# Patch embedding, selective-scan block and routed eight-expert feed-forward layer

A Trainium2 kernel in raw Bass, and a series of changes to it. Each change is traced through the code, then its result is given.

The kernel embeds patches and text into `hT`, normalises, runs a convolution and a selective scan, gates and projects the result, then routes tokens to eight experts. Each engine runs its own list of stages, and `fence` closes a stage: four engines drain, each adds one to `stage_done[k]`, and each waits for four. Inside a stage most loops go over 16 batches, or over scan tiles, with most buffers in pairs chosen by parity, and counted semaphores order every writer and reader. The scan covers two token ranges, with 32 tiles in the first and 128 in the second; `head` for tile `k` stands after `tail` for tile `k - 2`, and `until` waits for a named step of a given tile. The scan buffers are cut from the one array `work`; `s_a`, `s_L`, `s_w` and `s_c` are pairs, while `s_mask` and `s_u` are single.

## The inputs

The reference program's inputs, by name, type and shape:

~~~text
x: float32 [16, 3, 176, 208]
txt: float32 [16, 128, 128]
L0_tok_W: float32 [128, 768]
L0_tok_b: float32 [128]
L0_tok_cls_token: float32 [1, 1, 128]
L0_tok_pos_emb: float32 [1, 144, 1]
L0_attn_in_w: float32 [512, 128]
L0_attn_in_b: float32 [512]
L0_attn_conv_w: float32 [256, 1, 4]
L0_attn_conv_b: float32 [256]
L0_attn_xp_w: float32 [288, 256]
L0_attn_xp_b: float32 [288]
L0_attn_dt_w: float32 [256, 256]
L0_attn_dt_b: float32 [256]
L0_attn_A_log: float32 [256, 16]
L0_attn_D_skip: float32 [256]
L0_attn_out_w: float32 [128, 256]
L0_attn_out_b: float32 [128]
L0_attn_ln_g: float32 [128]
L0_attn_ln_b: float32 [128]
L0_ffn_Wr: float32 [128, 8]
L0_ffn_W1: float32 [8, 128, 512]
L0_ffn_b1: float32 [8, 512]
L0_ffn_W2: float32 [8, 512, 128]
L0_ffn_b2: float32 [8, 128]
~~~

## The kernel

This version passes the check below. Parts that the changes do not touch are left out, as marked.

~~~python
from contextlib import ExitStack
import concourse.bass as bass
from concourse import mybir
ALU = mybir.AluOpType
ACT = mybir.ActivationFunctionType
AX = mybir.AxisListType
F32 = mybir.dt.float32
BF16 = mybir.dt.bfloat16
I32 = mybir.dt.int32
P = 128
B = 16
NPATCH = 143
TI = NPATCH + 1
T = TI + 128
KT = 6
NH = 2
NS = 16
KC = 4
E = 8
FT = 4
CAP = 1024
CHUNK = 512
LOG_FLOOR = -13.815510557964274
LOG_EPS_HALF = 9.210340371976184
SERIES_BELOW = 1.0 / 128
NBITS = 30
RANGES = [(0, 64, 8), (64, T - 64, 2)]
V_INB, V_CB, V_DTIN, V_DTB, V_D, V_OUTB, V_LNG, V_LNB, V_EPS, V_LE, V_B1 = 0, 4, 6, 8, 10, 12, 13, 14, 15, 16, 17
V_B2 = V_B1 + E * FT
NV = V_B2 + E
def each_batch(eng, body):
    body(0, 0, True)
    body(1, 1, True)
    with eng.Fori(1, B // 2) as i:
        for s in range(2):
            body(i * 2 + s, s, False)
def skewed(eng, head, tail):
    head(0, 0, True)
    head(1, 1, True)
    tail(0, 0, True)
    head(2, 0, False)
    tail(1, 1, True)
    with eng.Fori(1, B // 2 - 1) as i:
        for s in range(2):
            head(i * 2 + s + 1, 1 - s, False)
# ... lines 46 to 49 left out
def nothing(*_):
    pass
def build_program(nc, patches, txt, tokw, tok_rows, tok_cols, vecs, inw, convw, xpw, xpb, dtw, alog, outw, wr,
                  w1, w2, ident_c, sel_c, group_c, below_c, mean_c, bits_i, bits_f, out):
    h_save = nc.dram_tensor("h_save", [P, B, T], F32, kind="Internal").ap()
    with ExitStack() as ctx:
        def sb(name, shape, dt=F32):
            return ctx.enter_context(nc.sbuf_tensor(name, shape, dt))
        def sem(name):
            return ctx.enter_context(nc.semaphore(name))
        bank = [ctx.enter_context(nc.psum_tensor(f"bank{i}", [P, 512], F32)) for i in range(8)]
        WORK = 10952
# ... lines 62 to 66 left out
        bc = sb("bc", [96, B, T], BF16)
        vec = sb("vec", [P, NV])
        hvec = sb("hvec", [P, NV])
        ident = sb("ident", [P, P])
        sel = sb("sel", [96, 32, P], BF16)
        meanm = sb("meanm", [P, P])
        diag = sb("diag", [P, NH, KC, P])
        diagD = sb("diagD", [P, NH, P])
        xpb_s = sb("xpb_s", [32, 1])
        inw_s = sb("inw_s", [P, 2 * NH * P])
        xpw_s = sb("xpw_s", [P, NH, 32 + NH * P])
        dtw_s = sb("dtw_s", [P, NH, NH * P])
        outw_s = sb("outw_s", [P, NH, P])
        convw_s = sb("convw_s", [P, NH * KC])
        negA = sb("negA", [P, NH, NS])
        wr_s = sb("wr_s", [P, E])
        def view(arr, off, *shape, rows=P, dtype=F32):
            size = 1
            for d in shape:
                size *= d
            v = arr[0:rows, off:off + (size if dtype != BF16 else size // 2)]
            if dtype != F32:
                v = v.bitcast(dtype)
            names = "abcd"[:len(shape)]
            return v if len(shape) == 1 else v.rearrange(
                f"p ({' '.join(names)}) -> p {' '.join(names)}", **dict(zip(names, shape)))
        hT = view(work, 0, B, T)
        oT = dt[:, :, :, :].rearrange("p b h t -> p (b h t)")[:, 0:B * T].rearrange("p (b t) -> p b t", b=B)
        class Scratch:
            def __init__(self, off=B * T):
                self.off = off
            def take(self, *shape, **kw):
                size = 1
                for d in shape:
                    size *= d
                v = view(work, self.off, *shape, **kw)
                self.off += size if kw.get("dtype") != BF16 else size // 2
                assert self.off <= WORK, self.off
                return v
            def two(self, *shape, **kw):
                return [self.take(*shape, **kw) for _ in range(2)]
        def row(arr, b):
            return arr[:, bass.ds(b, 1), :].rearrange("p o t -> p (o t)")
        def both(arr, b):
            return arr[:, bass.ds(b, 1), :, :].rearrange("p o h t -> p (o h) t")
        stage_done = [sem(f"stage{k}_done") for k in range(9)]
        def fence(eng, k):
            eng.drain().then_inc(stage_done[k], 1)
            eng.wait_ge(stage_done[k], 4)
        passed = sem("passed")
        def apart(eng):
            eng.sem_inc(passed, 1)
        block = ctx.enter_context(nc.Block())
        consts_in, late_in, text_in, tok_mm, tok_ev = (
            sem(n) for n in ("consts_in", "late_in", "text_in", "tok_mm", "tok_ev"))
        pat_in = [sem(f"pat_in{s}") for s in range(2)]
        m = Scratch()
        pat = m.two(KT, TI)
        tokw_s = m.take(KT, P)
        tokr_s = m.take(P, rows=3)
        tokc_s = m.take(TI, rows=3)
        EARLY = [(vec[:, :], vecs), (tokw_s, tokw), (tokr_s, tok_rows), (tokc_s, tok_cols), (meanm[:, :], mean_c)]
        LATE = [(ident[:, :], ident_c), (inw_s[:, :], inw), (convw_s[:, :], convw), (xpw_s[:, :, :], xpw),
                (xpb_s[:, :], xpb), (dtw_s[:, :, :], dtw), (negA[:, :, :], alog), (outw_s[:, :, :], outw),
                (wr_s[:, :], wr), (sel[:, :, :], sel_c)]
        def tok_sync(sp):
            for dst, src in EARLY:
                sp.dma_start(dst, src).then_inc(consts_in, 16)
            def load(b, s, first):
                if not first:
                    sp.wait_ge(tok_mm, b - 1)
                sp.dma_start(pat[s], patches[bass.ds(b, 1)].rearrange("o p k n -> (o p) k n")).then_inc(pat_in[s], 16)
            each_batch(sp, load)
        def tok_pool(pool):
            pool.dma_start(hT[:, :, TI:T], txt).then_inc(text_in, 16)
            for dst, src in LATE:
                pool.dma_start(dst, src).then_inc(late_in, 16)
        def tok_pe(pe):
            pe.wait_ge(consts_in, 16 * len(EARLY))
            def tok(b, s, first):
                if not first:
                    pe.wait_ge(tok_ev, b - 1)
                nc.tensor.matmul(bank[s][:, 0:TI], tokr_s, tokc_s, start=True, stop=False)
                pe.wait_ge(pat_in[s], (b - s) * 8 + 16)
                for k in range(KT):
                    mm = nc.tensor.matmul(bank[s][:, 0:TI], tokw_s[:, k, :], pat[s][:, k, :], start=False,
                                          stop=(k == KT - 1))
                mm.then_inc(tok_mm, 1)
            each_batch(pe, tok)
        def tok_act(act):
            def evict(b, s, first):
                act.wait_ge(tok_mm, b + 1)
                nc.scalar.copy(row(hT, b)[:, 0:TI], bank[s][:, 0:TI]).then_inc(tok_ev, 1)
            each_batch(act, evict)
            act.wait_ge(text_in, 16)
        m = Scratch()
        ln_sq, ln_log, ln_rs = m.two(T), m.two(T), m.two(T)
        class LayerNorm:
            def __init__(self, name, src, dst):
                self.src, self.dst = src, dst
                self.mean, self.cent, self.sq, self.var, self.log, self.rstd, self.out = (
                    sem(f"{name}_{n}") for n in ("mean", "cent", "sq", "var", "log", "rstd", "out"))
            def pe(self, pe):
                def mean(b, s, first):
                    if not first:
                        pe.wait_ge(self.cent, b - 1)
                    nc.tensor.matmul(bank[s][:, 0:T], meanm[:, :], row(self.src, b), start=True,
                                     stop=True).then_inc(self.mean, 1)
                def var(b, s, first):
                    pe.wait_ge(self.sq, b + 1)
                    if not first:
                        pe.wait_ge(self.log, b - 1)
                    nc.tensor.matmul(bank[2 + s][:, 0:T], meanm[:, :], ln_sq[s], start=True,
                                     stop=True).then_inc(self.var, 1)
# ... lines 181 to 183 left out
                def square(b, s, first):
                    act.wait_ge(self.cent, b + 1)
                    if not first:
                        act.wait_ge(self.var, b - 1)
                    nc.scalar.activation(ln_sq[s], row(self.dst, b), ACT.Square).then_inc(self.sq, 1)
                def rstd(b, s, first):
                    act.wait_ge(self.var, b + 1)
                    nc.scalar.activation(ln_log[s], bank[2 + s][:, 0:T], ACT.Ln,
                                         bias=vec[:, V_EPS:V_EPS + 1]).then_inc(self.log, 1)
                    act.wait_ge(self.log, b + 1)
                    if not first:
                        act.wait_ge(self.out, b - 1)
                    nc.scalar.activation(ln_rs[s], ln_log[s], ACT.Exp, scale=-0.5).then_inc(self.rstd, 1)
                skewed(act, square, rstd)
            def dve(self, dve, finish=None):
                def center(b, s, first):
                    dve.wait_ge(self.mean, b + 1)
                    nc.vector.tensor_tensor(row(self.dst, b), row(self.src, b), bank[s][:, 0:T],
                                            ALU.subtract).then_inc(self.cent, 1)
                def scale(b, s, first):
                    dve.wait_ge(self.rstd, b + 1)
                    nc.vector.tensor_tensor(row(self.dst, b), row(self.dst, b), ln_rs[s],
                                            ALU.mult).then_inc(self.out, 1)
                    if finish:
                        finish(b, s, first)
                skewed(dve, center, scale)
        ln_in = LayerNorm("ln_in", hT, xn)
        in_mm, in_ev, conv_mm, conv_th, conv_half, conv_out = (
            sem(n) for n in ("in_mm", "in_ev", "conv_mm", "conv_th", "conv_half", "conv_out"))
        negA_exp, setup_ok, h_saved = sem("negA_exp"), sem("setup_ok"), sem("h_saved")
        m = Scratch()
        xpad, cth, chalf = m.two(NH, T + KC - 1), m.two(NH, T), m.two(NH, T)
        def conv_setup_dve(dve):
            dve.wait_ge(late_in, 16 * len(LATE))
            dve.wait_ge(consts_in, 16 * len(EARLY))
            for h in range(NH):
                for k in range(KC):
# ... lines 221 to 228 left out
        SETUP = NH * (KC + 2) + 2
        def conv_pe(pe):
            pe.wait_ge(setup_ok, SETUP)
            def inproj(b, s, first):
                if not first:
                    pe.wait_ge(in_ev, b - 1)
                for h in range(NH):
                    mm = nc.tensor.matmul(bank[4 * s + h][:, 0:T], inw_s[:, h * P:(h + 1) * P], row(xn, b),
                                          start=True, stop=True)
                mm.then_inc(in_mm, 1)
# ... lines 239 to 248 left out
        def conv_act(act):
            act.wait_ge(late_in, 16 * len(LATE))
            nc.scalar.activation(negA[:, :, :], negA[:, :, :], ACT.Exp).then_inc(negA_exp, 1)
            act.wait_ge(setup_ok, SETUP)
            def evict(b, s, first):
                act.wait_ge(in_mm, b + 1)
                if not first:
                    act.wait_ge(conv_mm, b - 1)
                for h in range(NH):
                    a = nc.scalar.activation(xpad[s][:, h, KC - 1:], bank[4 * s + h][:, 0:T], ACT.Identity,
                                             bias=vec[:, V_INB + h:V_INB + h + 1])
                a.then_inc(in_ev, 1)
            def gate(b, s, first):
                act.wait_ge(conv_mm, b + 1)
                if not first:
                    act.wait_ge(conv_out, b - 1)
                for h in range(NH):
                    a = nc.scalar.activation(cth[s][:, h, :], bank[4 * s + 2 + h][:, 0:T], ACT.Tanh, scale=0.5,
                                             bias=hvec[:, V_CB + h:V_CB + h + 1])
                a.then_inc(conv_th, 1)
                for h in range(NH):
                    a = nc.scalar.activation(chalf[s][:, h, :], bank[4 * s + 2 + h][:, 0:T], ACT.Identity, scale=0.5,
                                             bias=hvec[:, V_CB + h:V_CB + h + 1])
                a.then_inc(conv_half, 1)
            skewed(act, evict, gate)
        def conv_dve(dve):
            def silu(b, s, first):
                dve.wait_ge(conv_th, b + 1)
                dve.wait_ge(conv_half, b + 1)
                nc.vector.scalar_tensor_tensor(both(xs, b), cth[s], 1.0, chalf[s], ALU.add,
                                               ALU.mult).then_inc(conv_out, 1)
            each_batch(dve, silu)
        (xp_mm, dtin_ev, bcf_ev, dt_mm, dt_abs, dt_exp, dt_log, dt_relu, dt_ser, dt_mask, dt_sel, dt_ok, dtx_ok,
         bc_cp, bc_sub, bz) = (sem(n) for n in (
             "xp_mm", "dtin_ev", "bcf_ev", "dt_mm", "dt_abs", "dt_exp", "dt_log", "dt_relu", "dt_ser", "dt_mask",
             "dt_sel", "dt_ok", "dtx_ok", "bc_cp", "bc_sub", "bz"))
        m = Scratch()
        dtin, dexp, dlog, drel = m.two(NH, T), m.two(NH, T), m.two(NH, T), m.two(NH, T)
        dser, dmask = m.take(NH, T), m.take(NH, T, dtype=I32)
        bcf, bcr = m.two(T, rows=32), m.take(T, rows=32)
        bcq = m.take(T, rows=32, dtype=BF16)
        def steps_pe(pe):
            def xproj(b, s, first):
                if not first:
                    pe.wait_ge(bcf_ev, b - 1)
                    pe.wait_ge(dtin_ev, b - 1)
                for k in range(NH):
                    nc.tensor.matmul(bank[3 * s][0:32, 0:T], xpw_s[:, k, 0:32], both(xs, b)[:, k, :],
                                     start=(k == 0), stop=(k == NH - 1))
                for h in range(NH):
                    for k in range(NH):
                        mm = nc.tensor.matmul(bank[3 * s + 1 + h][:, 0:T], xpw_s[:, k, 32 + h * P:32 + (h + 1) * P],
                                              both(xs, b)[:, k, :], start=(k == 0), stop=(k == NH - 1))
                mm.then_inc(xp_mm, 1)
            def steps(b, s, first):
                pe.wait_ge(dtin_ev, b + 1)
                if not (isinstance(b, int) and b == 0):
                    pe.wait_ge(dt_relu, b)
                for h in range(NH):
                    for k in range(NH):
                        mm = nc.tensor.matmul(bank[6 + h][:, 0:T], dtw_s[:, k, h * P:(h + 1) * P],
                                              dtin[s][:, k, :], start=(k == 0), stop=(k == NH - 1))
                mm.then_inc(dt_mm, 1)
            skewed(pe, xproj, steps)
        def steps_act(act):
            nc.scalar.preload_act_table_set("natural_log_exp_and_others")
            def evict(b, s, first):
                act.wait_ge(xp_mm, b + 1)
                if not first:
                    act.wait_ge(dt_mm, b - 1)
                for h in range(NH):
                    a = nc.scalar.activation(dtin[s][:, h, :], bank[3 * s + 1 + h][:, 0:T], ACT.Identity,
                                             bias=vec[:, V_DTIN + h:V_DTIN + h + 1])
                a.then_inc(dtin_ev, 1)
                if not first:
                    act.wait_ge(bc_sub, 2 * b - 2)
                nc.scalar.activation(bcf[s], bank[3 * s][0:32, 0:T], ACT.Identity, bias=xpb_s[:, :]).then_inc(bcf_ev, 1)
            def softplus(b, s, first):
                act.wait_ge(dt_mm, b + 1)
                if not first:
                    act.wait_ge(dt_sel, b - 1)
                    act.wait_ge(dt_ok, b - 1)
                for h in range(NH):
                    a = nc.scalar.activation(dexp[s][:, h, :], bank[6 + h][:, 0:T], ACT.Abs,
                                             bias=vec[:, V_DTB + h:V_DTB + h + 1])
                a.then_inc(dt_abs, 1)
                act.wait_ge(dt_abs, b + 1)
                nc.scalar.activation(dexp[s], dexp[s], ACT.Exp, scale=-1.0).then_inc(dt_exp, 1)
                act.wait_ge(dt_exp, b + 1)
                nc.scalar.activation(dlog[s], dexp[s], ACT.Ln, bias=1.0).then_inc(dt_log, 1)
            skewed(act, evict, softplus)
        def steps_dve(dve):
            def one(b, s, first):
                dve.wait_ge(dt_abs, b + 1)
                for h in range(NH):
                    a = nc.vector.tensor_scalar(drel[s][:, h, :], bank[6 + h][:, 0:T],
                                                vec[:, V_DTB + h:V_DTB + h + 1], 0.0, ALU.add, ALU.max)
                a.then_inc(dt_relu, 1)
                dve.wait_ge(dt_exp, b + 1)
                nc.vector.tensor_scalar(dser, dexp[s], 1.0 / 3, -0.5, ALU.mult, ALU.add).then_inc(dt_ser, 1)
                nc.vector.tensor_scalar(dmask, dexp[s], SERIES_BELOW, None, ALU.is_lt).then_inc(dt_mask, 1)
                dve.wait_ge(dt_ser, 3 * b + 1)
                nc.vector.tensor_tensor(dser, dser, dexp[s], ALU.mult).then_inc(dt_ser, 1)
                dve.wait_ge(dt_ser, 3 * b + 2)
                nc.vector.scalar_tensor_tensor(dser, dser, 1.0, dexp[s], ALU.add, ALU.mult).then_inc(dt_ser, 1)
                dve.wait_ge(dt_ser, 3 * b + 3)
                dve.wait_ge(dt_mask, b + 1)
                dve.wait_ge(dt_log, b + 1)
                apart(dve)
                nc.vector.copy_predicated(dlog[s], dmask, dser).then_inc(dt_sel, 1)
                dve.wait_ge(dt_sel, b + 1)
                nc.vector.tensor_tensor(both(dt, b), dlog[s], drel[s], ALU.add).then_inc(dt_ok, 1)
            each_batch(dve, one)
        def steps_pool(pool):
            def one(b, s, first):
                pool.wait_ge(bcf_ev, b + 1)
                apart(pool)
                nc.gpsimd.tensor_copy(row(bc, b)[0:32, :], bcf[s]).then_inc(bc_cp, 1)
                pool.wait_ge(bc_cp, 3 * b + 1)
                apart(pool)
                nc.gpsimd.tensor_tensor(bcr, bcf[s], row(bc, b)[0:32, :], ALU.subtract).then_inc(bc_sub, 1)
                pool.wait_ge(bc_sub, 2 * b + 1)
                apart(pool)
                nc.gpsimd.tensor_copy(bcq, bcr).then_inc(bc_cp, 1)
                pool.wait_ge(bc_cp, 3 * b + 2)
                apart(pool)
                nc.gpsimd.tensor_copy(row(bc, b)[32:64, :], bcq).then_inc(bc_cp, 1)
                nc.gpsimd.tensor_tensor(row(bc, b)[64:96, :], bcr, bcq, ALU.subtract).then_inc(bc_sub, 1)
                pool.wait_ge(bc_cp, 3 * b + 3)
                pool.wait_ge(bc_sub, 2 * b + 2)
                pool.wait_ge(dt_ok, b + 1)
                apart(pool)
                nc.gpsimd.tensor_tensor(both(dtx, b), both(dt, b), both(xs, b), ALU.mult).then_inc(dtx_ok, 1)
            each_batch(pool, one)
        TILE = max(NH * g * (1 + tl) for _, tl, g in RANGES)
        m = Scratch(0)
        s_mask, s_u = m.take(TILE), m.take(TILE)
        s_a, s_L, s_w = m.two(TILE), m.two(TILE), m.two(TILE)
        s_c = m.two(512)
        carryL, carryH = m.take(NS, B * NH), m.take(NS, B * NH)
        S = {n: sem(f"scan_{n}") for n in ("bmm", "cmm", "ccopy", "clip", "logsum", "logtail", "decay", "gate", "src",
                                           "inp", "state", "tail", "out", "ymm")}
        s_zero, s_pads, s_yD, s_yev = sem("scan_zero"), sem("scan_pads"), sem("scan_yD"), sem("scan_yev")
        def scan_starts(eng, *names):
            for n in names:
                eng.sem_inc(S[n], 2)
        def until(eng, name, k):
            eng.wait_ge(S[name], k + 3)
        class Tile:
            def __init__(self, r, g, n, s):
                self.t0, self.tl, self.gb = RANGES[r]
                self.first = r == 0
                self.k = sum(B // gb * NS for _, _, gb in RANGES[:r]) + g * NS + n
                self.g, self.n, self.s = g, n, s
                self.segs = self.gb * NH
            def flat(self, buf):
                return buf[:, 0:self.segs * (1 + self.tl)]
            def seg(self, buf):
                return self.flat(buf).rearrange("p (s t) -> p s t", s=self.segs)
            def body(self, buf):
                return self.seg(buf)[:, :, 1:]
            def body_bh(self, buf):
                return self.seg(buf).rearrange("p (b h) t -> p b h t", h=NH)[:, :, :, 1:]
            def array(self, arr):
                return arr[:, bass.ds(self.g * self.gb, self.gb), :, self.t0:self.t0 + self.tl]
            def rows_bc(self):
                return bc[:, bass.ds(self.g * self.gb, self.gb), self.t0:self.t0 + self.tl]
            def per_token(self, ap):
                return ap[:, 0:self.gb * self.tl].rearrange("p (b o t) -> p b o t", b=self.gb, o=1).to_broadcast(
                    [P, self.gb, NH, self.tl])
            def carry(self, arr):
                return arr[:, bass.ds(self.n, 1), bass.ds(self.g * self.segs, self.segs)].rearrange("p o s -> p (o s)")
        def one_range(eng, r, before_group, head, tail, after_group):
            with eng.Fori(0, B // RANGES[r][2]) as g:
                before_group(r, g)
                head(Tile(r, g, 0, 0))
                with eng.Fori(0, NS // 2 - 1) as i:
                    for s in range(2):
                        head(Tile(r, g, i * 2 + s + 1, 1 - s))
                        tail(Tile(r, g, i * 2 + s, s))
                head(Tile(r, g, NS - 1, 1))
                tail(Tile(r, g, NS - 2, 0))
                tail(Tile(r, g, NS - 1, 1))
                after_group(r, g)
        def tiles(eng, before_group, head, tail, after_group):
            for r in range(len(RANGES)):
                one_range(eng, r, before_group, head, tail, after_group)
        def group_number(r, g):
            return sum(B // gb for _, _, gb in RANGES[:r]) + g
        def scan_pe(pe):
# ... lines 439 to 450 left out
            def spread(x):
                n = x.gb * x.tl
                until(pe, "src", x.k - 2)
                nc.tensor.matmul(bank[x.s][:, 0:n], sel[:, bass.ds(x.n, 1), :].rearrange("p o m -> p (o m)"),
                                 x.rows_bc(), start=True, stop=True).then_inc(S["bmm"], 1)
                until(pe, "ccopy", x.k - 2)
                nc.tensor.matmul(bank[2 + x.s][:, 0:n],
                                 sel[:, bass.ds(x.n + NS, 1), :].rearrange("p o m -> p (o m)"),
                                 x.rows_bc(), start=True, stop=True).then_inc(S["cmm"], 1)
            def add_y(x):
                until(pe, "out", x.k)
                for j in range(2):
                    half = x.segs // 2
                    mm = nc.tensor.matmul(bank[4 + j][:, 0:half * x.tl], ident[:, :],
                                          x.body(s_w[x.s])[:, j * half:(j + 1) * half, :], start=False,
                                          stop=False, skip_group_check=True)
                mm.then_inc(S["ymm"], 1)
            tiles(pe, start_y, spread, add_y, nothing)
        def scan_act(act):
            scan_starts(act, "ccopy", "decay", "gate")
            act.sem_inc(s_yev, 1)
            act.wait_ge(h_saved, 16)
            def head(x):
                until(act, "clip", x.k)
                until(act, "state", x.k - 2)
                nc.scalar.activation(x.body(s_a[x.s]), x.body(s_u), ACT.Exp).then_inc(S["decay"], 1)
                until(act, "cmm", x.k)
                until(act, "out", x.k - 2)
                nc.scalar.copy(s_c[x.s][:, 0:x.gb * x.tl], bank[2 + x.s][:, 0:x.gb * x.tl]).then_inc(S["ccopy"], 1)
                until(act, "logtail" if x.first else "logsum", x.k)
                nc.scalar.activation(x.flat(s_L[x.s]), x.flat(s_L[x.s]), ACT.Tanh, scale=0.5,
                                     bias=vec[:, V_LE:V_LE + 1]).then_inc(S["gate"], 1)
            def end(r, g):
                t0, tl, gb = RANGES[r]
                until(act, "ymm", Tile(r, g, NS - 1, 1).k)
                half = gb // 2
                for j in range(2):
                    a = nc.scalar.copy(xs[:, bass.ds(g * gb + j * half, half), :, t0:t0 + tl],
                                       bank[4 + j][:, 0:half * NH * tl].rearrange("p (b h t) -> p b h t", b=half, h=NH))
                a.then_inc(s_yev, 1)
            tiles(act, nothing, head, nothing, end)
        def scan_dve(dve):
            scan_starts(dve, "clip", "logsum", "src", "inp", "state", "tail", "logtail")
            dve.wait_ge(h_saved, 16)
            def range_setup(r):
                t = Tile(r, 0, 0, 0)
                nc.vector.memset(t.flat(s_mask), 1.0).then_inc(s_zero, 1)
                dve.wait_ge(s_zero, 7 * r + 1)
                for buf in (s_mask, *s_a, s_u, *s_w):
                    nc.vector.memset(t.seg(buf)[:, :, 0:1], 0.0).then_inc(s_zero, 1)
                dve.wait_ge(s_zero, 7 * r + 7)
            def head(x):
                until(dve, "decay", x.k - 1)
                until(dve, "logsum", x.k - 1)
                if not x.first:
                    nc.vector.tensor_copy(x.seg(s_u)[:, :, 0:1], x.carry(carryL).rearrange(
                        "p (s o) -> p s o", o=1)).then_inc(s_pads, 1)
                for h in range(NH):
                    a = nc.vector.tensor_scalar(x.body_bh(s_u)[:, :, h, :], x.array(dt)[:, :, h, :],
                                                negA[:, h, bass.ds(x.n, 1)], LOG_FLOOR, ALU.mult, ALU.max)
                a.then_inc(S["clip"], 1)
                until(dve, "bmm", x.k)
                until(dve, "ymm", x.k - 2)
                nc.vector.tensor_tensor(x.body_bh(s_w[x.s]), x.array(dtx), x.per_token(bank[x.s]),
                                        ALU.mult).then_inc(S["src"], 1)
                if not x.first:
                    nc.vector.tensor_copy(x.seg(s_w[x.s])[:, :, 0:1], x.carry(carryH).rearrange(
                        "p (s o) -> p s o", o=1)).then_inc(s_pads, 1)
                    dve.wait_ge(s_pads, 2 * (x.k - NS * (B // RANGES[0][2])) + 2)
                until(dve, "clip", x.k)
                until(dve, "inp", x.k - 2)
                nc.vector.tensor_tensor_scan(x.flat(s_L[x.s]), x.flat(s_mask), x.flat(s_u), 0.0, ALU.mult,
                                             ALU.add).then_inc(S["logsum"], 1)
                if x.first:
                    until(dve, "logsum", x.k)
                    nc.vector.tensor_copy(x.carry(carryL), x.seg(s_L[x.s])[:, :, x.tl:].rearrange(
                        "p s o -> p (s o)")).then_inc(S["logtail"], 1)
            def tail(x):
                until(dve, "gate", x.k)
                until(dve, "src", x.k)
                nc.vector.scalar_tensor_tensor(x.body(s_w[x.s]), x.body(s_L[x.s]), 1.0, x.body(s_w[x.s]), ALU.add,
                                               ALU.mult).then_inc(S["inp"], 1)
                until(dve, "decay", x.k)
                until(dve, "inp", x.k)
                nc.vector.tensor_tensor_scan(x.flat(s_w[x.s]), x.flat(s_a[x.s]), x.flat(s_w[x.s]), 0.0, ALU.mult,
                                             ALU.add).then_inc(S["state"], 1)
                if x.first:
                    until(dve, "state", x.k)
                    nc.vector.tensor_copy(x.carry(carryH), x.seg(s_w[x.s])[:, :, x.tl:].rearrange(
                        "p s o -> p (s o)")).then_inc(S["tail"], 1)
            for r in range(len(RANGES)):
                if r:
                    until(dve, "ymm", Tile(r, 0, 0, 0).k - 1)
                range_setup(r)
                one_range(dve, r, nothing, head, tail, nothing)
        def scan_pool(pool):
            scan_starts(pool, "out")
            def times_c(x):
                until(pool, "tail" if x.first else "state", x.k)
                until(pool, "ccopy", x.k)
                apart(pool)
                nc.gpsimd.tensor_tensor(x.body_bh(s_w[x.s]), x.body_bh(s_w[x.s]), x.per_token(s_c[x.s]),
                                        ALU.mult).then_inc(S["out"], 1)
            tiles(pool, nothing, nothing, times_c, nothing)
        z_mm, z_th, z_half, z_silu, yz_ok, o_mm, o_ok, h_back = (
            sem(n) for n in ("z_mm", "z_th", "z_half", "z_silu", "yz_ok", "o_mm", "o_ok", "h_back"))
        m = Scratch()
        zth, zhalf = m.two(NH, T), m.two(NH, T)
        def gate_pe(pe):
            def z(b, s, first):
                if not first:
                    pe.wait_ge(z_half, b - 1)
                for h in range(NH):
                    mm = nc.tensor.matmul(bank[2 * s + h][:, 0:T], inw_s[:, (NH + h) * P:(NH + h + 1) * P],
                                          row(xn, b), start=True, stop=True)
                mm.then_inc(z_mm, 1)
            def outproj(b, s, first):
                pe.wait_ge(yz_ok, b + 1)
                if not first:
                    pe.wait_ge(o_ok, b - 1)
                for k in range(NH):
                    mm = nc.tensor.matmul(bank[4 + s][:, 0:T], outw_s[:, k, :], both(dtx, b)[:, k, :],
                                          start=(k == 0), stop=(k == NH - 1))
                mm.then_inc(o_mm, 1)
# ... lines 575 to 590 left out
            def silu(b, s, first):
                dve.wait_ge(z_th, b + 1)
                dve.wait_ge(z_half, b + 1)
                nc.vector.scalar_tensor_tensor(both(dtx, b), zth[s], 1.0, zhalf[s], ALU.add,
                                               ALU.mult).then_inc(z_silu, 1)
                dve.wait_ge(z_silu, b + 1)
                nc.vector.tensor_tensor(both(dtx, b), both(dtx, b), both(xs, b), ALU.mult).then_inc(yz_ok, 1)
            def residual(b, s, first):
                dve.wait_ge(o_mm, b + 1)
                nc.vector.scalar_tensor_tensor(row(oT, b), bank[4 + s][:, 0:T], vec[:, V_OUTB:V_OUTB + 1],
                                               row(xn, b), ALU.add, ALU.add).then_inc(o_ok, 1)
            skewed(dve, silu, residual)
        ln_blk = LayerNorm("ln_blk", oT, oT)
        aff_ok, h2_ok = sem("aff_ok"), sem("h2_ok")
        def block_dve(dve):
            def add(b, s, first):
                dve.wait_ge(ln_blk.out, b + 1)
                nc.vector.tensor_scalar(row(oT, b), row(oT, b), vec[:, V_LNG:V_LNG + 1], vec[:, V_LNB:V_LNB + 1],
                                        ALU.mult, ALU.add).then_inc(aff_ok, 1)
                dve.wait_ge(aff_ok, b + 1)
                nc.vector.tensor_tensor(row(hT, b), row(hT, b), row(oT, b), ALU.add).then_inc(h2_ok, 1)
            dve.wait_ge(h_back, 16)
            ln_blk.dve(dve, finish=add)
# ... lines 614 to 617 left out
        lg_mm, lg_ev, lg_moved, rt_in, rt_pe, rt_dve, rt_act, rt_cand, wt_moved, w_in = (
            sem(n) for n in ("lg_mm", "lg_ev", "lg_moved", "rt_in", "rt_pe", "rt_dve", "rt_act", "rt_cand", "wt_moved",
                             "w_in"))
        lg = view(bigy, 0, B, T, rows=E)
# ... lines 622 to 633 left out
        C_MAX, C_NEG, C_SUM, C_INV, C_THR, C_CNT, C_ADD, C_CAND, C_GT, C_EQ, C_PRI, C_NEED = range(12)
        def col(c):
            return sm[:, c:c + 1]
        def coli(c):
            return smi[:, c:c + 1]
        def logits_pe(pe):
            def one(b, s, first):
                if not first:
                    pe.wait_ge(lg_ev, b - 1)
                nc.tensor.matmul(bank[s][0:E, 0:T], wr_s[:, :], row(xn, b), start=True, stop=True).then_inc(lg_mm, 1)
            each_batch(pe, one)
        def logits_act(act):
            def one(b, s, first):
                act.wait_ge(lg_mm, b + 1)
                nc.scalar.copy(row(lg, b), bank[s][0:E, 0:T]).then_inc(lg_ev, 1)
            each_batch(act, one)
        def route_sync(sp):
            sp.wait_ge(lg_ev, B)
            for e in range(E):
                sp.dma_start(lgr[e * B:(e + 1) * B, :], lg[e:e + 1, :, :]).then_inc(lg_moved, 16)
            sp.wait_ge(rt_dve, R_WEIGHTS)
            for e in range(E):
                sp.dma_start(wrow[NS + e:NS + e + 1, :].rearrange("e (b t) -> e b t", b=B),
                             pick[e * B:(e + 1) * B, :]).then_inc(wt_moved, 16)
        R_BITS = 8
        R_WEIGHTS = R_BITS + 3 * NBITS + 11
        def route_pe(pe):
            n = [0]
            def mm(out_, lhsT, rhs, ve, ac=0):
                pe.wait_ge(rt_dve, ve)
                if ac:
                    pe.wait_ge(rt_act, ac)
                n[0] += 1
                nc.tensor.matmul(out_, lhsT, rhs, start=True, stop=True).then_inc(rt_pe, 1)
# ... lines 668 to 678 left out
        def route_act(act):
            act.wait_ge(rt_dve, 5)
            nc.scalar.activation(prob, lgr, ACT.Exp, bias=col(C_NEG), accum_out=col(C_SUM)).then_inc(rt_act, 1)
        def route_dve(dve):
            n = [0]
            def did(ins):
                n[0] += 1
                ins.then_inc(rt_dve, 1)
                dve.wait_ge(rt_dve, n[0])
# ... lines 688 to 739 left out
        M = {n: sem(f"moe_{n}") for n in ("hid", "gelu", "out", "wmm", "oev", "scaled", "added")}
        stored = sem("stored")
        hflat = work[:, 0:B * T]
        xflat = xn[:, :, :].rearrange("p b t -> p (b t)")
        def experts(eng, before, head, tail, after):
            def chunk(c, n):
                before(c, n)
                head(c, n, 0, 0)
                for e in range(E):
                    if e + 1 < E:
                        head(c, n, e + 1, (e + 1) % 2)
                    tail(c, n, e, e % 2)
                after(c, n)
            with eng.Fori(0, B * T // CHUNK) as c:
                chunk(c, CHUNK)
            chunk(B * T // CHUNK, B * T % CHUNK)
        def tokens(arr, c, n):
            return arr[:, bass.ds(c * CHUNK, n)]
        def moe_pe(pe):
            pe.wait_ge(w_in, 32)
            def hidden(c, n, e, s):
                k = c * E + e
                for f in range(FT):
                    pe.wait_ge(M["gelu"], k * FT + (f + 1))
                    nc.tensor.matmul(bank[f][:, 0:n], w1_s[:, bass.ds(e, 1), f * P:(f + 1) * P].rearrange(
                        "p o m -> p (o m)"), tokens(xflat, c, n), start=True, stop=True).then_inc(M["hid"], 1)
            def outputs(c, n, e, s):
# ... lines 767 to 775 left out
                mm.then_inc(M["out"], 1)
            pe.sem_inc(M["out"], 2)
            experts(pe, nothing, hidden, outputs, nothing)
        def moe_act(act):
            act.sem_inc(M["gelu"], FT)
            act.sem_inc(M["oev"], 2)
            def gelu(c, n, e, s):
                k = c * E + e
                act.wait_ge(M["out"], k + 1)
                for f in range(FT):
                    act.wait_ge(M["hid"], k * FT + (f + 1))
                    nc.scalar.activation(hid[s][:, f, 0:n], bank[f][:, 0:n], ACT.Gelu,
                                         bias=vec[:, bass.ds(e * FT + (V_B1 + f), 1)]).then_inc(M["gelu"], 1)
            def evict(c, n, e, s):
                k = c * E + e
                act.wait_ge(M["out"], k + 3)
                act.wait_ge(M["added"], k + 1)
                nc.scalar.activation(part[s][:, 0:n], bank[4 + s][:, 0:n], ACT.Identity,
                                     bias=vec[:, bass.ds(e + V_B2, 1)]).then_inc(M["oev"], 1)
            experts(act, nothing, gelu, evict, nothing)
        def moe_dve(dve):
            dve.sem_inc(M["scaled"], 2)
            dve.sem_inc(M["added"], 2)
            def add(c, n, e, s):
                k = c * E + e
# ... lines 801 to 809 left out
        def moe_sync(sp):
            def store(c, n):
                sp.wait_ge(M["added"], c * E + (E + 2))
                sp.dma_start(out[:, bass.ds(c * CHUNK, n)], tokens(hflat, c, n)).then_inc(stored, 16)
            with sp.Fori(0, B * T // CHUNK) as c:
                store(c, CHUNK)
            store(B * T // CHUNK, B * T % CHUNK)
            sp.wait_ge(stored, 16 * (B * T // CHUNK + 1))
# ... lines 818 to 832 left out
        def _(pe):
            for k, stage in enumerate((tok_pe, ln_in.pe, conv_pe, steps_pe, scan_pe, gate_pe, ln_blk.pe, ln_moe.pe)):
                stage(pe)
                fence(pe, k)
            logits_pe(pe)
            route_pe(pe)
            fence(pe, 8)
            moe_pe(pe)
        @block.scalar
        def _(act):
            for k, stage in enumerate((tok_act, ln_in.act, conv_act, steps_act, scan_act, gate_act, ln_blk.act,
                                       ln_moe.act)):
                stage(act)
                fence(act, k)
            logits_act(act)
            route_act(act)
            fence(act, 8)
            moe_act(act)
        @block.vector
        def _(dve):
            for k, stage in enumerate((nothing, ln_in.dve, lambda e: (conv_setup_dve(e), conv_dve(e)), steps_dve,
                                       scan_dve, gate_dve, block_dve, ln_moe.dve)):
                stage(dve)
                fence(dve, k)
            route_dve(dve)
            fence(dve, 8)
            moe_dve(dve)
        @block.gpsimd
        def _(pool):
            for k, stage in enumerate((tok_pool, nothing, nothing, steps_pool, lambda e: (e.wait_ge(h_saved, 16), scan_pool(e)),
                                       nothing, nothing, nothing, nothing)):
                stage(pool)
                fence(pool, k)
def kernel(x, txt, L0_tok_W, L0_tok_b, L0_tok_cls_token, L0_tok_pos_emb, L0_attn_in_w, L0_attn_in_b, L0_attn_conv_w,
           L0_attn_conv_b, L0_attn_xp_w, L0_attn_xp_b, L0_attn_dt_w, L0_attn_dt_b, L0_attn_A_log, L0_attn_D_skip,
# ... lines 868 to 874 left out
    def cols(v):
        return np.asarray(v).reshape(-1, P).T
    def halves(w):
        w = np.asarray(w)
        return w.reshape(-1, P, w.shape[1]).transpose(1, 0, 2)
    def const(v):
        return np.full((P, 1), v, f32)
# ... lines 882 to 894 left out
    arrays = {
# ... lines 896 to 919 left out
        "bits_i": np.tile(bits, (P, 1)),
        "bits_f": np.tile(bits.astype(f32), (P, 1)),
# ... lines 922 to 924 left out
    for name, a in arrays.items():
        ins[name + "_in"] = np.ascontiguousarray(a)
        aps[name] = nc.dram_tensor(name + "_in", a.shape, mybir.dt.from_np(a.dtype), kind="ExternalInput").ap()
    out = nc.dram_tensor("out", (P, B * T), F32, kind="ExternalOutput").ap()
# ... lines 929 to 932 left out
~~~

## The check

Each version is built for the chip and then run in the instruction-level simulator with its race detector on. The run must end, and the outputs must be finite and agree with the reference within bounds. A version can fail by a data race (a PSUM bank conflict among them), a semaphore race, a deadlock, NaN or inf, wrong values, a read of memory that it has not written, or a refusal by the build. The simulator fills memory that was never written with NaN and refuses most reads of bytes that still belong to an earlier tile.

## Change 1, to the kernel above

~~~diff
--- before.py
+++ after.py
@@ -113,9 +113,8 @@
         def fence(eng, k):
             eng.drain().then_inc(stage_done[k], 1)
             eng.wait_ge(stage_done[k], 4)
-        passed = sem("passed")
         def apart(eng):
-            eng.sem_inc(passed, 1)
+            eng.wait_ge(late_in, 16 * len(LATE))
         block = ctx.enter_context(nc.Block())
         consts_in, late_in, text_in, tok_mm, tok_ev = (
             sem(n) for n in ("consts_in", "late_in", "text_in", "tok_mm", "tok_ev"))
~~~

The change drops the `passed` semaphore and makes `apart` wait for `late_in` to reach `16 * len(LATE)` instead of incrementing `passed`. Two things are to be checked: whether `late_in` reaches that count before `steps_dve`, `steps_pool` and `scan_pool` call `apart` and stays there, and whether each instruction after `apart` still starts only after the waits written before it are met.

`LATE` has ten entries and `tok_pool` adds 16 to `late_in` for each, so the target is 160. In stage 2 `conv_act` begins with `act.wait_ge(late_in, 16 * len(LATE))`, ahead of the scalar engine's `fence(act, 2)`. That fence needs `stage_done[2]` at 4, one from each of four engines, so the vector and GpSimd engines leave stage 2 only after `late_in` has reached 160. `steps_dve` and `steps_pool` are stage 3 and `scan_pool` is stage 4. A `wait_ge` does not lower a count, so every new wait finds 160.

In `steps_dve` the stream still reads `dt_ser`, `dt_mask`, `dt_log`, then the met wait, then `nc.vector.copy_predicated`. In `times_c` it reads `tail` or `state`, `ccopy`, the met wait, then the multiply. The Trainium skill's page "PSUM — Partial Sum Buffer" calls the VectorE and GpSimdE queues strict FIFO, so nothing passes an unmet wait. What ordered these instructions was the waits in front of `apart`, and all of them remain.

Verdict: it passes the check.

Result: the version passed the check.

## Change 2, to the kernel above

~~~diff
--- before.py
+++ after.py
@@ -518,7 +518,6 @@
                         "p (s o) -> p s o", o=1)).then_inc(s_pads, 1)
                     dve.wait_ge(s_pads, 2 * (x.k - NS * (B // RANGES[0][2])) + 2)
                 until(dve, "clip", x.k)
-                until(dve, "inp", x.k - 2)
                 nc.vector.tensor_tensor_scan(x.flat(s_L[x.s]), x.flat(s_mask), x.flat(s_u), 0.0, ALU.mult,
                                              ALU.add).then_inc(S["logsum"], 1)
                 if x.first:
~~~

The change removes the wait on `inp` for tile `x.k - 2` that preceded the log-sum scan in `head` of `scan_dve`. Two things are to be checked: whether the `tail` read of `s_L[x.s]` for tile `x.k - 2` is finished before the scan overwrites that buffer, and whether the remaining waits order the Tanh of `scan_act` on `s_L[x.s]` before that overwrite.

`s_L[x.s]` is chosen by tile parity, so the scan of tile `k` overwrites what tile `k - 2` left. The vector engine runs `head(0)`, `head(1)`, `tail(0)`, `head(2)`, `tail(1)`, so `tail` for `k - 2` stands before `head` for `k`; at a group's end both remaining tails run before the next group's `head`. In that `tail`, `nc.vector.scalar_tensor_tensor` reads `x.body(s_L[x.s])` and increments `inp`. Before its own scan, the same `tail` executes `until(dve, "inp", x.k)`, which waits for `inp` at `(k - 2) + 3`. The removed line asked for that same count later on the same engine, so the read is finished.

The Tanh rewrites `s_L` in place and increments `gate`. `tail` for `k - 2` begins with `until(dve, "gate", x.k)`, so the vector engine has seen that Tanh end. In the first range the Tanh itself waits for `logtail`, which follows the carry copy out of `s_L`, so that reader is covered through `gate` too.

Verdict: it passes the check.

Result: the version passed the check.

## Change 3, on top of change 2

~~~diff
--- before.py
+++ after.py
@@ -501,7 +501,6 @@
                 dve.wait_ge(s_zero, 7 * r + 7)
             def head(x):
                 until(dve, "decay", x.k - 1)
-                until(dve, "logsum", x.k - 1)
                 if not x.first:
                     nc.vector.tensor_copy(x.seg(s_u)[:, :, 0:1], x.carry(carryL).rearrange(
                         "p (s o) -> p s o", o=1)).then_inc(s_pads, 1)
~~~

The change removes the wait on `logsum` for tile `x.k - 1` at the top of `head` in `scan_dve`, where the `inp` wait before the log-sum scan is already gone. Two things are to be checked: whether the scan of tile `x.k - 1` has finished reading `s_u` before `head` rewrites it in either range, and whether `s_L[x.s]` is free when the next scan writes it.

`s_u` is one buffer for every tile. The log-sum scan in `head` reads it whole as `x.flat(s_u)`, and its end is marked by `logsum`. In the first range `head` continues with `until(dve, "logsum", x.k)` for the carry copy, so there the scan is finished before the next `head`. In the second range, which starts at `k = 32`, `x.first` is false and that line is skipped. `head` for tile 33 then follows with only `until(dve, "decay", x.k - 1)`. That counts the Exp of tile 32, which needs `clip` of 32 and `state` of 30, both reachable without the scan of tile 32.

For `s_L[x.s]`, `tail` of tile `k - 2` has already waited for that tile's `gate` and `inp`, so this buffer is free.

The break is the copy into `x.seg(s_u)[:, :, 0:1]` in `head` of tile 33, ahead of the `clip` writes. The Trainium skill's page "VectorE: DVE Perf Modes" says an operation that is not held starts earlier, so queue order does not prove the scan's reads are over: this write races with them.

Verdict: it fails with a data race.

Result: the version failed with a data race.

~~~text
RaceCondition: Single-core race (core 0)
WRITE(work) without proper synchronization with prior op READ(work) which is DVE instruction #466, but this WRITE is only synchronized with DVE instructions through #465.
Prior Instruction I-3081 : DVE TensorScalarPtr wait:S[scan_clip]>=R[DVE_tmp_3059] out=[dt.float32@work_set+4160:[[10952, 128], [1, 836]]] in=[dt.float32@work_set:[[10952, 128], [1, 836]], 0, dt.float32@work_set+1040:[[10952, 128], [1, 836]]] op0=AluOpType.mult reverse0=False op1=AluOpType.add reverse1=False apply_transpose=False is_tensor_scalar_addr=False is_scalar_tensor_tensor=True is_tensor_tensor_scan=True negate_second_output=False  update:S[scan_logsum]++1
[cut]
~~~

## Change 4, to the kernel above

~~~diff
--- before.py
+++ after.py
@@ -303,6 +303,7 @@
             def steps(b, s, first):
                 pe.wait_ge(dtin_ev, b + 1)
                 if not (isinstance(b, int) and b == 0):
+                    pe.wait_ge(dt_abs, b)
                     pe.wait_ge(dt_relu, b)
                 for h in range(NH):
                     for k in range(NH):
@@ -501,7 +502,6 @@
                 dve.wait_ge(s_zero, 7 * r + 7)
             def head(x):
                 until(dve, "decay", x.k - 1)
-                until(dve, "logsum", x.k - 1)
                 if not x.first:
                     nc.vector.tensor_copy(x.seg(s_u)[:, :, 0:1], x.carry(carryL).rearrange(
                         "p (s o) -> p s o", o=1)).then_inc(s_pads, 1)
~~~

The change adds a wait on `dt_abs` in `steps` of `steps_pe` and removes the `logsum` wait for tile `x.k - 1` from `head` in `scan_dve`. Two things are to be checked: whether `dt_abs` reaches `b` without depending on the matmuls that now wait for it, and whether the previous scan has finished reading `s_u` before `head` overwrites it in both ranges.

`dt_abs` gets one increment per batch from the Abs in `softplus`. In `steps_dve` the operations that lead to `dt_relu` for batch `b - 1` stand behind `dve.wait_ge(dt_abs, b + 1)` evaluated for that batch, a count of `b`. So `dt_relu` at `b`, which `steps` already awaited, implies `dt_abs` at `b`. The new wait adds no dependency, and its matmuls for batch `b` are not needed to meet it.

`s_u` is single, and the log-sum scan reads all of `x.flat(s_u)` before adding to `logsum`. In the first range `until(dve, "logsum", x.k)` before the carry copy still makes the engine wait for that scan. In the second range, from `k = 32`, the branch is skipped. The `inp` wait for `x.k - 2` sits before the scan and covers older work. `head` for tile 33 meets `decay` of tile 32, whose Exp depends on `clip` of 32 and `state` of 30, not on the scan of 32. Its first write, the copy into `x.seg(s_u)[:, :, 0:1]`, is therefore unordered against the scan still reading `s_u`; being behind it on the queue is not completion.

Verdict: it fails with a data race.

Result: the version failed with a data race.

~~~text
RaceCondition: Single-core race (core 0)
WRITE(work) without proper synchronization with prior op READ(work) which is DVE instruction #466, but this WRITE is only synchronized with DVE instructions through #465.
Prior Instruction I-3091 : DVE TensorScalarPtr wait:S[scan_inp]>=R[DVE_tmp_3071] out=[dt.float32@work_set+4160:[[10952, 128], [1, 836]]] in=[dt.float32@work_set:[[10952, 128], [1, 836]], 0, dt.float32@work_set+1040:[[10952, 128], [1, 836]]] op0=AluOpType.mult reverse0=False op1=AluOpType.add reverse1=False apply_transpose=False is_tensor_scalar_addr=False is_scalar_tensor_tensor=True is_tensor_tensor_scan=True negate_second_output=False  update:S[scan_logsum]++1
[cut]
~~~
